# Earlier start for second-pass accumulations, split weight loads, remainder rows of the adjacency on the Pool DMA queue, and a reordered Scalar loop

A Trainium2 kernel in raw Bass, reviewed for correctness before it was run.

## The reference

~~~python
import numpy as np
import jax
import jax.numpy as jnp
def _softmax(x, axis=-1):
    return jax.nn.softmax(x, axis=axis)
def _gelu(x):
    return jax.nn.gelu(x, approximate=True)
def _silu(x):
    return jax.nn.silu(x)
def _sigmoid(x):
    return jax.nn.sigmoid(x)
def _layernorm(x, axis=-1, eps=1e-05):
    m = jnp.mean(x, axis=axis, keepdims=True)
    v = jnp.var(x, axis=axis, keepdims=True)
    return (x - m) / jnp.sqrt(v + eps)
def _scatter_add(tgt, idx, src, axis=0):
    return tgt.at[idx].add(src)
def _segment_sum(src, seg, n):
    return jax.ops.segment_sum(src, seg, n)
kernel_name = 'mk_adj_resnorm_d1_adj_r2_8c29f2'
def setup_inputs(seed: int=0):
    np.random.seed(seed)
    _w = jnp.asarray
    def _rec_inputs():
        import jax
        import jax.numpy as jnp
        _gk = jax.random.key(seed)
        x = -0.000929 + 1 * jax.random.normal(jax.random.fold_in(_gk, 1), (1354, 128), jnp.float32)
        _a = jax.random.bernoulli(jax.random.fold_in(_gk, 2), 0.00295421, (1354, 1354))
        _af = _a.astype(jnp.float32)
        adj = _af
        return (x, adj)
    x, adj = _rec_inputs()
    def _L0_gnn_setup():
        import jax, jax.numpy as jnp
        import numpy as np
        N = 4096
        F_IN = 128
        FILTERS = 128
        EDGE_PROB = 0.004
        key = jax.random.key(seed)
        k_x, k_a, k_w1, k_w2, k_w3 = jax.random.split(key, 5)
        x = jax.random.normal(k_x, (N, F_IN), dtype=jnp.float32)
        A = (jax.random.uniform(k_a, (N, N)) < EDGE_PROB).astype(jnp.float32)
        scale = 1.0 / np.sqrt(F_IN)
        W1 = jax.random.normal(k_w1, (F_IN, FILTERS), dtype=jnp.float32) * scale
        W2 = jax.random.normal(k_w2, (F_IN, FILTERS), dtype=jnp.float32) * scale
        W3 = jax.random.normal(k_w3, (F_IN, FILTERS), dtype=jnp.float32) * scale
        return {'x': x, 'A': A, 'W1': W1, 'W2': W2, 'W3': W3}
    _L0_gnn_all = _L0_gnn_setup()
    _L0_gnn_in = {k: v for k, v in _L0_gnn_all.items() if k in ('W1', 'W2', 'W3')}
    del _L0_gnn_all
    return {'x': x, 'adj': adj, 'L0_gnn_W1': _L0_gnn_in['W1'], 'L0_gnn_W2': _L0_gnn_in['W2'], 'L0_gnn_W3': _L0_gnn_in['W3']}
def reference(x, adj, L0_gnn_W1, L0_gnn_W2, L0_gnn_W3):
    import jax
    import jax.numpy as jnp
    def _L0_gnn_ref(x, A, W1, W2, W3):
        import jax, jax.numpy as jnp
        import numpy as np
        N = 4096
        F_IN = 128
        FILTERS = 128
        EDGE_PROB = 0.004
        A2 = A @ A
        A3 = A2 @ A
        f1 = A @ x @ W1
        f2 = A2 @ x @ W2
        f3 = A3 @ x @ W3
        return (f1 + f2 + f3) / 3.0
    x = _layernorm(x + _L0_gnn_ref(x, adj, L0_gnn_W1, L0_gnn_W2, L0_gnn_W3), axis=-1)
    return x
_drawn_inputs = setup_inputs
def setup_inputs(seed=0):
    import zlib
    import numpy as np
    out = dict(_drawn_inputs(seed))
    spreads = {}
    factors = {}
    for name, (base, spread) in spreads.items():
        noise = np.random.default_rng([zlib.crc32(name.encode()), seed]).standard_normal(out[name].shape)
        drawn = base * np.exp(spread * noise) if base else spread * noise
        out[name] = jnp.asarray(drawn.astype(out[name].dtype))
    for name, factor in factors.items():
        out[name] = (out[name] * factor).astype(out[name].dtype)
    return out
~~~

## The kernel before

This version passed the check below.

~~~python
from contextlib import ExitStack
import concourse.bass as bass
from concourse import mybir
F32 = mybir.dt.float32
F32R = mybir.dt.float32r
BF16 = mybir.dt.bfloat16
U16 = mybir.dt.uint16
I32 = mybir.dt.int32
ALU = mybir.AluOpType
ACT = mybir.ActivationFunctionType
AX = mybir.AxisListType
P = 128
Q = 32
G = P // Q
EPS = 1e-5
LEAD = 2
WARM = 6
SLOTS = 4
def gnn_resnorm(nc: bass.Bass, x: bass.AP, adj: bass.AP, w1: bass.AP, w2: bass.AP, w3: bass.AP, out: bass.AP):
    N, F = x.shape
    T = -(-N // (G * Q))
    SPAN = T * Q
    TAIL = N - (G - 1) * SPAN
    TF = TAIL // Q
    REST = TAIL - TF * Q
    assert F == P and 0 < REST and TF < T
    with ExitStack() as ctx:
        def sb(name, shape, dt):
            return ctx.enter_context(nc.sbuf_tensor(name, shape, dt))
        def sem(name):
            return ctx.enter_context(nc.semaphore(name))
        a_nat = sb("a_nat", [P, T, G, SPAN], F32)
        NT = 2
        a_turned = sb("a_turned", [P, NT, T, P], F32)
        a_t = sb("a_t", [P, T, T, P], F32R)
        x_sb = sb("x_sb", [P, T, F], F32)
        x_t = sb("x_t", [P, T, 2, P], F32R)
        w_sb = sb("w_sb", [P, 3, F], F32)
        w_pair = sb("w_pair", [P, 3, 2, F], F32R)
        v_even = sb("v_even", [P, T, 2, F], F32R)
        v_odd = sb("v_odd", [P, T, 2, F], F32R)
        v = [v_even, v_odd, v_even]
        ident = sb("ident", [P, P], F32)
        ones = sb("ones", [P, 1], F32)
        warm = sb("warm", [P, 512], BF16)
        eps = sb("eps", [P, 1], F32)
        t0_sb = sb("t0_sb", [P, 2, 2, F], F32)
        u0_sb = sb("u0_sb", [P, 2, 2, F], F32)
        t_sb = sb("t_sb", [P, SLOTS, F], F32)
        u_sb = sb("u_sb", [P, SLOTS, F], F32)
        y_sb = sb("y_sb", [P, T, F], F32)
        stats = sb("stats", [P, T, 6], F32)
        moments = sb("moments", [P, T, 2], F32)
        std = sb("std", [P, T], F32)
        rstd = sb("rstd", [P, T], F32)
        shift = sb("shift", [P, T], F32)
        low_out = sb("low_out", [P, G * SPAN], BF16)
        low_sum = sb("low_sum", [P, T], F32)
        low_all = sb("low_all", [P, 1], F32)
        flag = sb("flag", [1, 1], I32)
        g_factor = [sb(f"g_factor{i}", [P, T, F], F32) for i in range(2)]
        g_xt = sb("g_xt", [P, 2, P], F32R)
        a_stage = a_turned[:, 0, :, :]
        a_rows = a_turned[:, 1, :, :].rearrange("p s m -> p (s m)")
        bank = [ctx.enter_context(nc.psum_tensor(f"bank{i}", [P, 512], F32)) for i in range(8)]
        xt_ps, v0_ps = bank[0:2], bank[2:4]
        XB = 4
        XG = [(a, min(a + XB, T)) for a in range(0, T, XB)]
        VG = [(a, min(a + 2, T)) for a in range(0, T, 2)]
        def bank_of(n):
            return 4 + n % 4 if n < T else (n - T) % 8
        last_user = {}
        previous = []
        for n in range(3 * T):
            previous.append(last_user.get(bank_of(n)))
            last_user[bank_of(n)] = n
        order = []
        AHEAD = 4
        begun = [0] * AHEAD
        for t in range(T):
            order.append((t, 0, T))
            i = t - (T - 1 - AHEAD)
            if 0 <= i < AHEAD:
                begun[i] = t - 1
                order.append((T + i, 0, begun[i]))
        order += [(T + i, begun[i], T - 1) for i in range(AHEAD)]
        order += [(T + i, T - 1, T) for i in range(AHEAD)]
        order += [(n, 0, T) for n in range(T + AHEAD, 2 * T)]
        order += [(2 * T + i, 0, T - 1) for i in range(2)]
        order += [(2 * T + i, T - 1, T) for i in range(2)]
        order += [(n, 0, T) for n in range(2 * T + 2, 3 * T)]
        early = {1: 0, 4: 1}
        early_store = {2: 0, 5: 1}
        act_checks = dict(zip((T + 1, T + 3, T + 5, T + 7, 2 * T, 2 * T + 2), range(0, T, 2)))
        dve_checks = dict(zip((T, T + 2, T + 4, T + 6, T + 8), range(1, T, 2)))
        verdict = 2 * T + 4
        assert len(act_checks) + len(dve_checks) == T and len(early) == LEAD and max(early) < len(VG)
        warm_ready, ident_ready, pads_ready, columns_ready, consts_ready = map(
            sem, ("warm_ready", "ident_ready", "pads_ready", "columns_ready", "consts_ready"))
        x_in, w_in, w_high, w_ready = map(sem, ("x_in", "w_in", "w_high", "w_ready"))
        a_in = [sem(f"a_in{t}") for t in range(T)]
        xt_done, xt_high, xt_ready = map(sem, ("xt_done", "xt_high", "xt_ready"))
        v0_done, v0_part, v0_sum, v0_high, v0_ready = map(sem, ("v0_done", "v0_part", "v0_sum", "v0_high", "v0_ready"))
        at_turned, at_ready = map(sem, ("at_turned", "at_ready"))
        mm_done, part_ready, sum_ready, high_ready, low_ready = map(
            sem, ("mm_done", "part_ready", "sum_ready", "high_ready", "low_ready"))
        lowsum_act, lowsum_dve, lowall_ready, flag_done, flag_ready = map(sem, ("lowsum_act", "lowsum_dve", "lowall_ready", "flag_done", "flag_ready"))
        stats_ready, mom_ready, std_ready, rstd_ready, shift_ready, y_ready, out_done = map(
            sem, ("stats_ready", "mom_ready", "std_ready", "rstd_ready", "shift_ready", "y_ready", "out_done"))
        g_rows, g_at, g_x, g_mm, g_part, g_sum = map(sem, ("g_rows", "g_at", "g_x", "g_mm", "g_part", "g_sum"))
        x_dmas = []
        for g in range(G):
            e = T if g < G - 1 else TF
            x_dmas.append((x_sb[g * Q:(g + 1) * Q, 0:e, :],
                           x[g * SPAN:g * SPAN + e * Q, :].rearrange("(t c) f -> c t f", c=Q)))
        x_dmas.append((x_sb[(G - 1) * Q:(G - 1) * Q + REST, TF, :], x[N - REST:N, :]))
        def a_dmas(t):
            got = []
            for g in range(G):
                w = SPAN if g < G - 1 else TAIL
                hs = G if t < TF else G - 1
                rows = bass.AP(tensor=adj.tensor, offset=adj.offset + t * Q * N + g * SPAN,
                               ap=[[N, Q], [SPAN * N, hs], [1, w]])
                got.append((a_nat[g * Q:(g + 1) * Q, t, 0:hs, 0:w], rows))
                if t == TF:
                    got.append((a_nat[g * Q:g * Q + REST, t, G - 1, 0:w],
                                adj[N - REST:N, g * SPAN:g * SPAN + w]))
            return got
        out_dmas = []
        for a, b in ((0, 5), (5, TF)):
            for g in range(G):
                out_dmas.append((b, out[g * SPAN + a * Q:g * SPAN + b * Q, :].rearrange("(t c) f -> c t f", c=Q),
                                 y_sb[g * Q:(g + 1) * Q, a:b, :]))
        out_dmas.append((TF + 1, out[N - REST:N, :], y_sb[(G - 1) * Q:(G - 1) * Q + REST, TF, :]))
        for t in range(TF, T):
            rows = bass.AP(tensor=out.tensor, offset=out.offset + t * Q * F, ap=[[SPAN * F, G - 1], [F, Q], [1, F]])
            out_dmas.append((t + 1, rows, y_sb[0:(G - 1) * Q, t, :]))
        def low_words(t):
            return a_nat[:, t, :, :].rearrange("p h j -> p (h j)").bitcast(U16)[:, 0:2 * G * SPAN:2]
        block = ctx.enter_context(nc.Block())
        @block.sync
        def _(sp):
            for dst, src in x_dmas:
                if dst.shape[0] == REST:
                    sp.wait_ge(pads_ready, 1)
                sp.dma_start(dst, src).then_inc(x_in, 16)
            for t in range(T):
                for dst, src in a_dmas(t):
                    if dst.shape[0] == REST:
                        sp.wait_ge(pads_ready, 2)
                    sp.dma_start(dst, src).then_inc(a_in[t], 16)
            for need, dst, src in out_dmas:
                sp.wait_ge(y_ready, need)
                sp.dma_start(dst, src).then_inc(out_done, 16)
            sp.wait_ge(flag_ready, 1)
            general = sp.value_load(flag[0:1, 0:1], min_val=0, max_val=1)
            with sp.If(general > 0):
                sp.wait_ge(y_ready, 2 * T)
                for _, dst, src in out_dmas:
                    sp.dma_start(dst, src).then_inc(out_done, 16)
                sp.wait_ge(out_done, 32 * len(out_dmas))
            sp.wait_ge(out_done, 16 * len(out_dmas))
        @block.gpsimd
        def _(pool):
            nc.gpsimd.memset(x_sb[(G - 1) * Q:, TF:, :], 0.0).then_inc(pads_ready, 1)
            pool.wait_ge(pads_ready, 1)
            nc.gpsimd.memset(ident[:], 0.0).then_inc(ident_ready, 1)
            pool.wait_ge(ident_ready, 1)
            nc.gpsimd.affine_select(out=ident[:], in_=ident[:], compare_op=ALU.not_equal, fill=1.0, base=0,
                                    pattern=[[-1, P]], channel_multiplier=1).then_inc(ident_ready, 1)
            pool.wait_ge(ident_ready, 2)
            nc.gpsimd.memset(a_nat[:, TF:, G - 1, :], 0.0).then_inc(pads_ready, 1)
            pool.wait_ge(pads_ready, 2)
            pool.wait_ge(w_high, 1)
            nc.gpsimd.tensor_tensor(w_pair[:, :, 1, :], w_sb[:, :, :], w_pair[:, :, 0, :].bitcast(F32),
                                    ALU.subtract).then_inc(w_ready, 1)
            for i, (a, b) in enumerate(VG):
                pool.wait_ge(v0_high, i + 1)
                nc.gpsimd.tensor_tensor(v[0][:, a:b, 1, :], u0_sb[:, i % 2, 0:b - a, :], v[0][:, a:b, 0, :].bitcast(F32),
                                        ALU.subtract).then_inc(v0_ready, 1)
            for n in range(2 * T):
                p, t = divmod(n, T)
                pool.wait_ge(high_ready, n + 1)
                nc.gpsimd.tensor_tensor(v[p + 1][:, t, 1, :], u_sb[:, n % SLOTS, :], v[p + 1][:, t, 0, :].bitcast(F32),
                                        ALU.subtract).then_inc(low_ready, 1)
        @block.scalar
        def _(act):
            for i, w in ((2, w3), (1, w2), (0, w1)):
                act.dma_start(w_sb[:, i, :], w).then_inc(w_in, 16)
            def store_at(t):
                act.wait_ge(at_turned, t + 1)
                nc.scalar.activation(a_t[:, t, :, :], a_turned[:, t % NT, :, :], ACT.Copy).then_inc(at_ready, 1)
            def check_low(t):
                if t:
                    act.wait_ge(lowsum_act, t // 2)
                nc.scalar.activation(low_out[:, :], low_words(t), ACT.Copy,
                                     accum_out=low_sum[:, t:t + 1]).then_inc(lowsum_act, 1)
            act.wait_ge(consts_ready, 1)
            nc.scalar.activation(std[:, 0:1], eps[:, :], ACT.Sqrt)
            act.wait_ge(w_in, 48)
            nc.scalar.activation(w_pair[:, :, 0, :], w_sb[:, :, :], ACT.Copy).then_inc(w_high, 1)
            for i, (a, b) in enumerate(XG):
                act.wait_ge(xt_done, i + 1)
                nc.scalar.activation(x_t[:, a:b, 0, :], xt_ps[i % 2][:, 0:(b - a) * P].rearrange("p (t n) -> p t n", n=P),
                                     ACT.Copy).then_inc(xt_high, 1)
            def part0(i):
                a, b = VG[i]
                ps = v0_ps[i % 2][:, 0:(b - a) * 2 * F].rearrange("p (t h f) -> p t h f", h=2, f=F)
                act.wait_ge(v0_done, i + 1)
                if i >= 2:
                    act.wait_ge(v0_sum, i - 1)
                nc.scalar.activation(t0_sb[:, i % 2, 0:b - a, :], ps[:, :, 1, :], ACT.Copy).then_inc(v0_part, 1)
            def high0(i):
                a, b = VG[i]
                act.wait_ge(v0_sum, i + 1)
                nc.scalar.activation(v[0][:, a:b, 0, :], u0_sb[:, i % 2, 0:b - a, :], ACT.Copy).then_inc(v0_high, 1)
            part0(0)
            for i in range(len(VG)):
                if i + 1 < len(VG):
                    part0(i + 1)
                high0(i)
                if i in early_store:
                    store_at(early_store[i])
            def part(n):
                act.wait_ge(mm_done, n + 1)
                if n >= SLOTS:
                    act.wait_ge(sum_ready, n - SLOTS + 1)
                nc.scalar.activation(t_sb[:, n % SLOTS, :], bank[bank_of(n)][:, F:2 * F], ACT.Copy).then_inc(part_ready, 1)
            def high(n):
                p, t = divmod(n, T)
                act.wait_ge(sum_ready, n + 1)
                if p == 1:
                    act.wait_ge(mm_done, T)
                nc.scalar.activation(v[p + 1][:, t, 0, :], u_sb[:, n % SLOTS, :], ACT.Copy).then_inc(high_ready, 1)
            for n in range(2 * T):
                part(n)
                if n in act_checks:
                    check_low(act_checks[n])
                high(n)
                if n + LEAD < T:
                    store_at(n + LEAD)
            def root(n):
                t = n % T
                act.wait_ge(mom_ready, n + 1)
                nc.scalar.activation(std[:, t:t + 1], moments[:, t, 1:2], ACT.Sqrt, bias=eps[:, :]).then_inc(std_ready, 1)
            def normalise(n):
                t = n % T
                act.wait_ge(shift_ready, n + 1)
                nc.scalar.activation(y_sb[:, t, :], y_sb[:, t, :], ACT.Identity, bias=shift[:, t:t + 1],
                                     scale=rstd[:, t:t + 1]).then_inc(y_ready, 1)
            for t in range(T):
                root(t)
                if 2 * T + t in act_checks:
                    check_low(act_checks[2 * T + t])
                if t >= 1:
                    normalise(t - 1)
            normalise(T - 1)
            act.wait_ge(flag_ready, 1)
            general = act.value_load(flag[0:1, 0:1], min_val=0, max_val=1)
            with act.If(general > 0):
                for t in range(T):
                    root(T + t)
                    normalise(T + t)
        @block.vector
        def _(dve):
            nc.vector.memset(warm[:], 0.0).then_inc(warm_ready, 1)
            nc.vector.memset(eps[:], EPS).then_inc(consts_ready, 1)
            nc.vector.memset(ones[:], 1.0).then_inc(consts_ready, 1)
            nc.vector.memset(a_nat[(G - 1) * Q:, 0:TF, :, TAIL:], 0.0).then_inc(columns_ready, 1)
            nc.vector.memset(a_nat[(G - 1) * Q:, TF:, 0:G - 1, TAIL:], 0.0).then_inc(columns_ready, 1)
            def turn_a(t):
                dve.wait_ge(a_in[t], 16 * len(a_dmas(t)))
                dve.wait_ge(pads_ready, 2)
                dve.wait_ge(columns_ready, 2)
                if t >= NT:
                    dve.wait_ge(at_ready, t - NT + 1)
                nc.vector.transpose(a_turned[:, t % NT, :, :].rearrange("p s (h r) -> p h s r", r=Q),
                                    a_nat[:, t, :, :].rearrange("p h (s c) -> p h s c", c=Q)).then_inc(at_turned, 1)
            for i, (a, b) in enumerate(XG):
                dve.wait_ge(xt_high, i + 1)
                nc.vector.tensor_tensor(x_t[:, a:b, 1, :], xt_ps[i % 2][:, 0:(b - a) * P].rearrange("p (t n) -> p t n", n=P),
                                        x_t[:, a:b, 0, :].bitcast(F32), ALU.subtract).then_inc(xt_ready, 1)
            for i, (a, b) in enumerate(VG):
                ps = v0_ps[i % 2][:, 0:(b - a) * 2 * F].rearrange("p (t h f) -> p t h f", h=2, f=F)
                dve.wait_ge(v0_part, i + 1)
                if i >= 2:
                    dve.wait_ge(v0_ready, i - 1)
                nc.vector.tensor_tensor(u0_sb[:, i % 2, 0:b - a, :], ps[:, :, 0, :], t0_sb[:, i % 2, 0:b - a, :],
                                        ALU.add).then_inc(v0_sum, 1)
                if i in early:
                    turn_a(early[i])
            def add_up(n):
                dve.wait_ge(part_ready, n + 1)
                if n >= SLOTS:
                    dve.wait_ge(low_ready, n - SLOTS + 1)
                nc.vector.tensor_tensor(u_sb[:, n % SLOTS, :], bank[bank_of(n)][:, 0:F], t_sb[:, n % SLOTS, :], ALU.add
                                        ).then_inc(sum_ready, 1)
            for n in range(2 * T):
                if n + LEAD < T and n == 0:
                    turn_a(LEAD)
                add_up(n)
                if n + LEAD + 1 < T:
                    turn_a(n + LEAD + 1)
                if n in dve_checks:
                    t = dve_checks[n]
                    nc.vector.tensor_reduce(low_sum[:, t:t + 1], low_words(t), AX.X, ALU.max).then_inc(lowsum_dve, 1)
            def invert(n):
                t = n % T
                dve.wait_ge(std_ready, n + 1)
                nc.vector.reciprocal(rstd[:, t:t + 1], std[:, t:t + 1]).then_inc(rstd_ready, 1)
            def find_shift(n):
                t = n % T
                dve.wait_ge(rstd_ready, n + 1)
                nc.vector.scalar_tensor_tensor(shift[:, t:t + 1], moments[:, t, 0:1], -1.0, rstd[:, t:t + 1],
                                               ALU.mult, ALU.mult).then_inc(shift_ready, 1)
            for t in range(T):
                n = 2 * T + t
                ps = bank[bank_of(n)]
                dve.wait_ge(mm_done, n + 1)
                dve.wait_ge(sum_ready, n - SLOTS + 1)
                nc.vector.scalar_tensor_tensor(t_sb[:, n % SLOTS, :], ps[:, F:2 * F], 1.0 / 3.0, x_sb[:, t, :],
                                               ALU.mult, ALU.add).then_inc(part_ready, 1)
                if t >= 1:
                    invert(t - 1)
                dve.wait_ge(part_ready, n + 1)
                nc.vector.scalar_tensor_tensor(y_sb[:, t, :], ps[:, 0:F], 1.0 / 3.0, t_sb[:, n % SLOTS, :],
                                               ALU.mult, ALU.add).then_inc(sum_ready, 1)
                if t >= 1:
                    find_shift(t - 1)
                dve.wait_ge(sum_ready, n + 1)
                nc.vector.bn_stats(stats[:, t, :], y_sb[:, t, :]).then_inc(stats_ready, 1)
                dve.wait_ge(stats_ready, t + 1)
                nc.vector.bn_aggr(moments[:, t, :], stats[:, t, :]).then_inc(mom_ready, 1)
                if n == verdict:
                    dve.wait_ge(lowsum_act, len(act_checks))
                    dve.wait_ge(lowsum_dve, len(dve_checks))
                    nc.vector.tensor_reduce(low_all[:], low_sum[:], AX.X, ALU.add).then_inc(lowall_ready, 1)
                if n == verdict + 2:
                    dve.wait_ge(flag_done, 1)
                    nc.vector.tensor_scalar(flag[:], bank[bank_of(verdict + 1)][0:1, 511:512], 1.0, None, ALU.min
                                            ).then_inc(flag_ready, 1)
            invert(T - 1)
            find_shift(T - 1)
            general = dve.value_load(flag[0:1, 0:1], min_val=0, max_val=1)
            with dve.If(general > 0):
                dve.wait_ge(out_done, 16 * len(out_dmas))
                nc.vector.memset(low_all[:], 0.0).then_inc(g_sum, 1)
                for q in range(4):
                    with dve.Fori(0, T) as t:
                        m = q * T + t
                        if q < 3:
                            nc.vector.tensor_copy(g_xt[:, :, :], x_t[:, bass.ds(t, 1), :, :].rearrange(
                                "p o h n -> p (o h) n").bitcast(F32)).then_inc(g_x, 1)
                        if q >= 1:
                            nc.vector.tensor_copy(a_rows, a_nat[:, bass.ds(t, 1), :, :].rearrange("p o h j -> p (o h j)")
                                                  ).then_inc(g_rows, 1)
                            dve.wait_ge(g_rows, m - T + 1)
                            nc.vector.transpose(a_stage.rearrange("p s (h r) -> p h s r", r=Q),
                                                a_rows.rearrange("p (h s c) -> p h s c", h=G, c=Q)).then_inc(g_at, 1)
                        dve.wait_ge(g_mm, m + 1)
                        if q < 3:
                            nc.vector.tensor_copy(t_sb[:, 0, :], bank[0][:, F:2 * F]).then_inc(g_part, 1)
                            dve.wait_ge(g_part, m + 1)
                            nc.vector.tensor_tensor(g_factor[q % 2][:, bass.ds(t, 1), :].rearrange("p o f -> p (o f)"),
                                                    bank[0][:, 0:F], t_sb[:, 0, :], ALU.add).then_inc(g_sum, 1)
                        else:
                            nc.vector.scalar_tensor_tensor(y_sb[:, bass.ds(t, 1), :].rearrange("p o f -> p (o f)"),
                                                           bank[0][:, 0:F], 1.0 / 3.0,
                                                           x_sb[:, bass.ds(t, 1), :].rearrange("p o f -> p (o f)"),
                                                           ALU.mult, ALU.add).then_inc(g_sum, 1)
                dve.wait_ge(g_sum, 4 * T + 1)
                for t in range(T):
                    nc.vector.bn_stats(stats[:, t, :], y_sb[:, t, :]).then_inc(stats_ready, 1)
                    dve.wait_ge(stats_ready, T + t + 1)
                    nc.vector.bn_aggr(moments[:, t, :], stats[:, t, :]).then_inc(mom_ready, 1)
                    invert(T + t)
                    find_shift(T + t)
        @block.tensor
        def _(pe):
            pe.wait_ge(warm_ready, 1)
            for i in range(WARM):
                nc.tensor.matmul(bank[4 + i % 4][:, :], warm[:, 0:P], warm[:, :], start=True, stop=True)
            pe.wait_ge(ident_ready, 2)
            pe.wait_ge(pads_ready, 1)
            pe.wait_ge(x_in, 16 * len(x_dmas))
            def transpose_x(i):
                a, b = XG[i]
                if i >= 2:
                    pe.wait_ge(xt_ready, i - 1)
                for k in range(a, b):
                    mm = nc.tensor.transpose(xt_ps[i % 2][:, (k - a) * P:(k - a + 1) * P], x_sb[:, k, :], ident[:])
                mm.then_inc(xt_done, 1)
            def times_w(ps, t, w, stop):
                nc.tensor.matmul(ps, x_t[:, t, 0, :], w_pair[:, w, :, :].rearrange("p h f -> p (h f)"), start=True, stop=False)
                return nc.tensor.matmul(ps, x_t[:, t, 1, :], w_pair[:, w, :, :].rearrange("p h f -> p (h f)"),
                                        start=False, stop=stop)
            transpose_x(0)
            transpose_x(1)
            pe.wait_ge(w_ready, 1)
            for i, (a, b) in enumerate(VG):
                if i == 1:
                    transpose_x(2)
                pe.wait_ge(xt_ready, (b - 1) // XB + 1)
                if i >= 2:
                    pe.wait_ge(v0_sum, i - 1)
                for t in range(a, b):
                    mm = times_w(v0_ps[i % 2][:, (t - a) * 2 * F:(t - a + 1) * 2 * F], t, 2, True)
                mm.then_inc(v0_done, 1)
            factor_waits = [0] * 3
            for n, s0, s1 in order:
                p, t = divmod(n, T)
                ps = bank[bank_of(n)][:, 0:2 * F]
                if s0 == 0:
                    if previous[n] is not None:
                        pe.wait_ge(sum_ready, previous[n] + 1)
                    elif n >= T:
                        pe.wait_ge(v0_sum, len(VG))
                    if p < 2:
                        times_w(ps, t, 1 - p, False)
                if p == 0:
                    pe.wait_ge(at_ready, t + 1)
                for s in range(s0, s1):
                    if s >= factor_waits[p]:
                        factor_waits[p] = s + 1
                        if p == 0:
                            pe.wait_ge(v0_ready, s // 2 + 1)
                        else:
                            pe.wait_ge(low_ready, (p - 1) * T + s + 1)
                    mm = nc.tensor.matmul(ps, a_t[:, t, s, :], v[p][:, s, :, :].rearrange("p h f -> p (h f)"),
                                          start=(p == 2 and s == 0), stop=(s == T - 1))
                if s1 == T:
                    mm.then_inc(mm_done, 1)
                if n == verdict + 2:
                    pe.wait_ge(consts_ready, 2)
                    pe.wait_ge(lowall_ready, 1)
                    pe.wait_ge(sum_ready, verdict + 2)
                    nc.tensor.matmul(bank[bank_of(verdict + 1)][0:1, 511:512], low_all[:], ones[:],
                                     start=True, stop=True).then_inc(flag_done, 1)
            pe.wait_ge(flag_ready, 1)
            general = pe.value_load(flag[0:1, 0:1], min_val=0, max_val=1)
            with pe.If(general > 0):
                ps = bank[0]
                for q in range(4):
                    pe.wait_ge(g_sum, q * T + 1)
                    with pe.Fori(0, T) as t:
                        m = q * T + t
                        pe.wait_ge(g_sum, m + 1)
                        if q < 3:
                            pe.wait_ge(g_x, m + 1)
                            for h in range(2):
                                mm = nc.tensor.matmul(ps[:, 0:2 * F], g_xt[:, h, :],
                                                      w_pair[:, 2 - q, :, :].rearrange("p h f -> p (h f)"),
                                                      start=(h == 0), stop=(q == 0 and h == 1))
                        if q >= 1:
                            pe.wait_ge(g_at, m - T + 1)
                            for s in range(T):
                                mm = nc.tensor.matmul(ps[:, 0:F], a_stage[:, s, :], g_factor[(q - 1) % 2][:, s, :],
                                                      start=(q == 3 and s == 0), stop=(s == T - 1))
                        mm.then_inc(g_mm, 1)
_INS = ["x", "adj", "L0_gnn_W1", "L0_gnn_W2", "L0_gnn_W3"]
def kernel(**inputs):
    import numpy as _np
    import concourse.bacc as _bacc
    from concourse import mybir as _mybir
    from concourse.bass_utils import run_bass_kernel_spmd as _run
    nc = _bacc.Bacc("TRN2", target_bir_lowering=False, num_devices=1)
    arrays, args = {}, []
    for name in _INS:
        a = _np.ascontiguousarray(inputs[name])
        arrays[f"in_{name}_dram"] = a
        args.append(nc.dram_tensor(f"in_{name}_dram", a.shape, _mybir.dt.from_np(a.dtype), kind="ExternalInput").ap())
    shape = inputs["x"].shape
    args.append(nc.dram_tensor("out_0_dram", shape, _mybir.dt.float32, kind="ExternalOutput").ap())
    gnn_resnorm(nc, *args)
    r = _run(nc, [arrays], core_ids=[0])
    return r.results[0]["out_0_dram"]
~~~

## The change

The change shortens the start of the kernel and fills TensorE's idle time during the first pass. Up to four second-pass tiles now accumulate as soon as each factor row-block exists, limited by `SPARE`, and the W2 products of the first four tiles are issued during the v0 phase. W3 is loaded and split alone so that v0 can begin early, while W1, W2 and the ten-row remainder of `adj` travel on the Pool queue. ScalarE stores the next turned block before it rounds the current sum, so that TensorE gets its stationary operand sooner.

~~~diff
--- before.py
+++ after.py
@@ -75,15 +75,19 @@
             previous.append(last_user.get(bank_of(n)))
             last_user[bank_of(n)] = n
         order = []
         AHEAD = 4
+        SPARE = 7
         begun = [0] * AHEAD
         for t in range(T):
             order.append((t, 0, T))
-            i = t - (T - 1 - AHEAD)
-            if 0 <= i < AHEAD:
-                begun[i] = t - 1
-                order.append((T + i, 0, begun[i]))
+            left = SPARE
+            for i in range(AHEAD):
+                more = min(t - 1 - begun[i], left) if t < T - 1 else 0
+                if more > 0:
+                    order.append((T + i, begun[i], begun[i] + more))
+                    begun[i] += more
+                    left -= more
         order += [(T + i, begun[i], T - 1) for i in range(AHEAD)]
         order += [(T + i, T - 1, T) for i in range(AHEAD)]
         order += [(n, 0, T) for n in range(T + AHEAD, 2 * T)]
         order += [(2 * T + i, 0, T - 1) for i in range(2)]
@@ -96,9 +100,10 @@
         verdict = 2 * T + 4
         assert len(act_checks) + len(dve_checks) == T and len(early) == LEAD and max(early) < len(VG)
         warm_ready, ident_ready, pads_ready, columns_ready, consts_ready = map(
             sem, ("warm_ready", "ident_ready", "pads_ready", "columns_ready", "consts_ready"))
-        x_in, w_in, w_high, w_ready = map(sem, ("x_in", "w_in", "w_high", "w_ready"))
+        x_in, w3_in, w12_in, w_high, w_ready = map(sem, ("x_in", "w3_in", "w12_in", "w_high", "w_ready"))
+        a_rest_in = sem("a_rest_in")
         a_in = [sem(f"a_in{t}") for t in range(T)]
         xt_done, xt_high, xt_ready = map(sem, ("xt_done", "xt_high", "xt_ready"))
         v0_done, v0_part, v0_sum, v0_high, v0_ready = map(sem, ("v0_done", "v0_part", "v0_sum", "v0_high", "v0_ready"))
         at_turned, at_ready = map(sem, ("at_turned", "at_ready"))
@@ -112,21 +117,22 @@
         for g in range(G):
             e = T if g < G - 1 else TF
             x_dmas.append((x_sb[g * Q:(g + 1) * Q, 0:e, :],
                            x[g * SPAN:g * SPAN + e * Q, :].rearrange("(t c) f -> c t f", c=Q)))
-        x_dmas.append((x_sb[(G - 1) * Q:(G - 1) * Q + REST, TF, :], x[N - REST:N, :]))
+        x_dmas.insert(1, (x_sb[(G - 1) * Q:(G - 1) * Q + REST, TF, :], x[N - REST:N, :]))
         def a_dmas(t):
             got = []
             for g in range(G):
                 w = SPAN if g < G - 1 else TAIL
                 hs = G if t < TF else G - 1
                 rows = bass.AP(tensor=adj.tensor, offset=adj.offset + t * Q * N + g * SPAN,
                                ap=[[N, Q], [SPAN * N, hs], [1, w]])
                 got.append((a_nat[g * Q:(g + 1) * Q, t, 0:hs, 0:w], rows))
-                if t == TF:
-                    got.append((a_nat[g * Q:g * Q + REST, t, G - 1, 0:w],
-                                adj[N - REST:N, g * SPAN:g * SPAN + w]))
             return got
+        a_rest = []
+        for g in range(G):
+            w = SPAN if g < G - 1 else TAIL
+            a_rest.append((a_nat[g * Q:g * Q + REST, TF, G - 1, 0:w], adj[N - REST:N, g * SPAN:g * SPAN + w]))
         out_dmas = []
         for a, b in ((0, 5), (5, TF)):
             for g in range(G):
                 out_dmas.append((b, out[g * SPAN + a * Q:g * SPAN + b * Q, :].rearrange("(t c) f -> c t f", c=Q),
@@ -145,10 +151,8 @@
                     sp.wait_ge(pads_ready, 1)
                 sp.dma_start(dst, src).then_inc(x_in, 16)
             for t in range(T):
                 for dst, src in a_dmas(t):
-                    if dst.shape[0] == REST:
-                        sp.wait_ge(pads_ready, 2)
                     sp.dma_start(dst, src).then_inc(a_in[t], 16)
             for need, dst, src in out_dmas:
                 sp.wait_ge(y_ready, need)
                 sp.dma_start(dst, src).then_inc(out_done, 16)
@@ -170,11 +174,16 @@
                                     pattern=[[-1, P]], channel_multiplier=1).then_inc(ident_ready, 1)
             pool.wait_ge(ident_ready, 2)
             nc.gpsimd.memset(a_nat[:, TF:, G - 1, :], 0.0).then_inc(pads_ready, 1)
             pool.wait_ge(pads_ready, 2)
-            pool.wait_ge(w_high, 1)
-            nc.gpsimd.tensor_tensor(w_pair[:, :, 1, :], w_sb[:, :, :], w_pair[:, :, 0, :].bitcast(F32),
-                                    ALU.subtract).then_inc(w_ready, 1)
+            for i, w in enumerate((w1, w2)):
+                pool.dma_start(w_sb[:, i, :], w).then_inc(w12_in, 16)
+            for dst, src in a_rest:
+                pool.dma_start(dst, src).then_inc(a_rest_in, 16)
+            for i, (a, b) in enumerate(((2, 3), (0, 2))):
+                pool.wait_ge(w_high, i + 1)
+                nc.gpsimd.tensor_tensor(w_pair[:, a:b, 1, :], w_sb[:, a:b, :], w_pair[:, a:b, 0, :].bitcast(F32),
+                                        ALU.subtract).then_inc(w_ready, 1)
             for i, (a, b) in enumerate(VG):
                 pool.wait_ge(v0_high, i + 1)
                 nc.gpsimd.tensor_tensor(v[0][:, a:b, 1, :], u0_sb[:, i % 2, 0:b - a, :], v[0][:, a:b, 0, :].bitcast(F32),
                                         ALU.subtract).then_inc(v0_ready, 1)
@@ -184,10 +193,9 @@
                 nc.gpsimd.tensor_tensor(v[p + 1][:, t, 1, :], u_sb[:, n % SLOTS, :], v[p + 1][:, t, 0, :].bitcast(F32),
                                         ALU.subtract).then_inc(low_ready, 1)
         @block.scalar
         def _(act):
-            for i, w in ((2, w3), (1, w2), (0, w1)):
-                act.dma_start(w_sb[:, i, :], w).then_inc(w_in, 16)
+            act.dma_start(w_sb[:, 2, :], w3).then_inc(w3_in, 16)
             def store_at(t):
                 act.wait_ge(at_turned, t + 1)
                 nc.scalar.activation(a_t[:, t, :, :], a_turned[:, t % NT, :, :], ACT.Copy).then_inc(at_ready, 1)
             def check_low(t):
@@ -196,14 +204,16 @@
                 nc.scalar.activation(low_out[:, :], low_words(t), ACT.Copy,
                                      accum_out=low_sum[:, t:t + 1]).then_inc(lowsum_act, 1)
             act.wait_ge(consts_ready, 1)
             nc.scalar.activation(std[:, 0:1], eps[:, :], ACT.Sqrt)
-            act.wait_ge(w_in, 48)
-            nc.scalar.activation(w_pair[:, :, 0, :], w_sb[:, :, :], ACT.Copy).then_inc(w_high, 1)
+            act.wait_ge(w3_in, 16)
+            nc.scalar.activation(w_pair[:, 2, 0, :], w_sb[:, 2, :], ACT.Copy).then_inc(w_high, 1)
             for i, (a, b) in enumerate(XG):
                 act.wait_ge(xt_done, i + 1)
                 nc.scalar.activation(x_t[:, a:b, 0, :], xt_ps[i % 2][:, 0:(b - a) * P].rearrange("p (t n) -> p t n", n=P),
                                      ACT.Copy).then_inc(xt_high, 1)
+            act.wait_ge(w12_in, 32)
+            nc.scalar.activation(w_pair[:, 0:2, 0, :], w_sb[:, 0:2, :], ACT.Copy).then_inc(w_high, 1)
             def part0(i):
                 a, b = VG[i]
                 ps = v0_ps[i % 2][:, 0:(b - a) * 2 * F].rearrange("p (t h f) -> p t h f", h=2, f=F)
                 act.wait_ge(v0_done, i + 1)
@@ -235,11 +245,11 @@
             for n in range(2 * T):
                 part(n)
                 if n in act_checks:
                     check_low(act_checks[n])
-                high(n)
                 if n + LEAD < T:
                     store_at(n + LEAD)
+                high(n)
             def root(n):
                 t = n % T
                 act.wait_ge(mom_ready, n + 1)
                 nc.scalar.activation(std[:, t:t + 1], moments[:, t, 1:2], ACT.Sqrt, bias=eps[:, :]).then_inc(std_ready, 1)
@@ -268,9 +278,11 @@
             nc.vector.memset(ones[:], 1.0).then_inc(consts_ready, 1)
             nc.vector.memset(a_nat[(G - 1) * Q:, 0:TF, :, TAIL:], 0.0).then_inc(columns_ready, 1)
             nc.vector.memset(a_nat[(G - 1) * Q:, TF:, 0:G - 1, TAIL:], 0.0).then_inc(columns_ready, 1)
             def turn_a(t):
-                dve.wait_ge(a_in[t], 16 * len(a_dmas(t)))
+                dve.wait_ge(a_in[t], 16 * G)
+                if t == TF:
+                    dve.wait_ge(a_rest_in, 16 * len(a_rest))
                 dve.wait_ge(pads_ready, 2)
                 dve.wait_ge(columns_ready, 2)
                 if t >= NT:
                     dve.wait_ge(at_ready, t - NT + 1)
@@ -405,8 +417,12 @@
                     pe.wait_ge(v0_sum, i - 1)
                 for t in range(a, b):
                     mm = times_w(v0_ps[i % 2][:, (t - a) * 2 * F:(t - a + 1) * 2 * F], t, 2, True)
                 mm.then_inc(v0_done, 1)
+                if 1 <= i <= 4:
+                    if i == 1:
+                        pe.wait_ge(w_ready, 2)
+                    times_w(bank[bank_of(i - 1)][:, 0:2 * F], i - 1, 1, False)
             factor_waits = [0] * 3
             for n, s0, s1 in order:
                 p, t = divmod(n, T)
                 ps = bank[bank_of(n)][:, 0:2 * F]
@@ -414,9 +430,9 @@
                     if previous[n] is not None:
                         pe.wait_ge(sum_ready, previous[n] + 1)
                     elif n >= T:
                         pe.wait_ge(v0_sum, len(VG))
-                    if p < 2:
+                    if 4 <= n < 2 * T:
                         times_w(ps, t, 1 - p, False)
                 if p == 0:
                     pe.wait_ge(at_ready, t + 1)
                 for s in range(s0, s1):
~~~

## The check

The check is the build for the chip, then a run in the instruction-level simulator with its race detector on. The run must end, and the outputs must be finite and agree with the reference within bounds. The ways it can end:

A. it passes
B. a data race: two accesses to the same memory (SBUF, PSUM or DRAM) that nothing orders, a PSUM bank conflict among them
C. a semaphore race: a wait that different increments can meet, or an increment or clear that is not ordered with a wait and can change what the wait sees
D. deadlock or hang: instructions wait on each other for ever, whether the build finds the cycle, the simulator stops, or the run times out
E. NaN or inf turns up in an output or on the way
F. wrong values: finite, but they differ from the reference by more than the check allows
G. a read of memory that was never written or still holds another tile's data, or an access out of bounds
H. the build refuses the kernel: no space, an operand or instruction that the hardware rules do not allow, or a check of the builder such as low-precision accumulation
I. the chip stops the program with an error

## The review, before the run

Sizes: N=1354, T=11, SPAN=352, TAIL=298, TF=9, REST=10; VG has 6 groups and XG has 3.

**Order list.** For t=2..9, `min(t - 1 - begun[i], left)` is 1 for each of four tiles. That uses 4 of the 7 spare, so `begun` equals t-1 after each trip and ends at 8. No early piece reaches `s1 == T`. Tiles then run 8..10 and 10..11, every s occurs once, and `mm_done` still rises in order 0..10, 11..14, and so on, as `part(n)` assumes.

**Deadlock, the place deserving least trust.** After tile t, TensorE waits `low_ready` ≥ t-1.
- That needs Pool's step t-2, hence `high(t-2)`, which now follows `store_at(t)`.
- `store_at(t)` needs `turn_a(t)`, which VectorE runs after `add_up(t-3)` (for t=2, before `add_up(0)`). It also needs `at_ready` ≥ t-1, given by `store_at(t-2)`.
- `add_up(t-3)` needs `part(t-3)` and an older `low_ready`. `part(t-2)` needs `mm_done` t-1, already given.
- Nothing in this chain needs a later TensorE instruction, so there is no cycle.

**Startup waits.** TensorE waits `w_ready` 2 at i==1.
- Pool's second split needs `w_high` 2, which ScalarE gives after `xt_done` 3 and `w12_in` 32.
- `transpose_x(2)`, the source of `xt_done` 3, is issued at the top of i==1, before that wait. It needs only `xt_ready` 1.
- `w_ready` 1 needs `w3_in`, VectorE's `consts_ready` 1 and Pool's constants. Pool issues its DMAs before any wait on `w_high`. No cycle.

**PSUM.**
- The moved `times_w(bank[bank_of(i - 1)]...)` covers n=0..3 in banks 4..7. Only the warm-up matmuls, which nobody reads, used those banks before.
- `if 4 <= n < 2 * T` skips exactly those four tiles, so each still opens with one `start=True` and weight index 1.
- Tiles 11..14 open in banks 0..3 after `v0_sum` 6. By then VectorE has finished with `v0_ps` and, earlier in its program, with `xt_ps`. ScalarE's reads precede through `v0_part` and `xt_high`.
- At most one group is open per bank, so no `first_mm` clears another group's bits (the Trainium skill, "PSUM — Partial Sum Buffer").
- Tiles 4..10 still wait `sum_ready` of the previous user.

**Operands of the moved products.** They read `x_t` blocks 0..3, covered by `xt_ready` ≥ 1, and `w_pair[:, 1]`, covered by `w_ready` 2. The v0 products read only `w_pair[:, 2]`, disjoint from the later writes to 0:2.

**Weights.** `enumerate((w1, w2))` fills slots 0 and 1, and W3 keeps slot 2. The wait for 32 covers both DMAs. Pool's read of `w_sb` is ordered by DMA, then ScalarE's wait, then `w_high`.

**Remainder of `adj`.**
- Pool waits `pads_ready` 2 after the memset of `a_nat[:, TF:, G - 1, :]` before issuing `a_rest`.
- `turn_a(9)` waits `a_rest_in` 64, which is four DMAs of 16.
- Each `a_in[t]` gets exactly four DMAs, matching `16 * G`.
- Removing SP's wait is safe, because its remaining blocks at t≥9 touch only h 0..2.
- Later `check_low` reads follow through `at_turned`, or on VectorE itself.

**x loads.** The remainder DMA moves to position 1 and keeps its `pads_ready` wait. The total is still 5×16, and TensorE waits for all of it.

**Reused buffers.** `u_sb`, `t_sb` and `a_turned` guards are unchanged. `high` in pass 1 still waits `mm_done` 11 before overwriting `v_even`. Early pass-1 pieces read only `v_odd`, behind `low_ready` s+1.

**Build.** No new SBUF buffers are added. The total is about 210,200 bytes per partition, under the roughly 208 KiB left after the descriptor scratch that the Trainium skill ("SBUF — State Buffer") describes, so the first Pool DMAs fit. They are plain fp32 copies with matching shapes. Semaphores number about 55.

**Numerics.** Each tile's accumulation order is the same: x·W first, then s ascending. Results should match the previous version.

Chances: A 90%, B 3%, C 1%, D 3%, E 0.5%, F 1%, G 0.5%, H 1%, I 0%.
Forecast: A

## The result

The version failed with a data race.

~~~text
RaceCondition: Single-core race (core 0)
READ(a_t) without proper synchronization with prior op WRITE(a_t) which is Activation instruction #26, but this READ is only synchronized with Activation instructions through #24.
Prior Instruction I-286 : ACT Activation wait:S[at_turned]>=4 out=[dt.float32r@a_t_set+4224:[[15488, 128], [1, 1408]]] in=[dt.float32@a_turned_set+1408:[[2816, 128], [1, 1408]], 0, 1, 0] func=ActivationFunctionType.Copy  update:S[at_ready]++1
Current Instruction I-1173 :  PE Matmult out=[dt.float32@bank3_set:[[512, 128], [1, 256]]] in=[dt.float32r@v_odd_set:[[2816, 128], [1, 256]], dt.float32r@a_t_set+4224:[[15488, 128], [1, 128]]] start_tensor_calc=False stop_tensor_calc=False tile_size=(128, 128) tile_position=(0, 0) 
~~~

## The repair

A later version passed the same check. Against the failing version:

~~~diff
--- before.py
+++ after.py
@@ -14,7 +14,7 @@
 G = P // Q
 EPS = 1e-5
 LEAD = 2
-WARM = 6
+WARM = 10
 SLOTS = 4
 def gnn_resnorm(nc: bass.Bass, x: bass.AP, adj: bass.AP, w1: bass.AP, w2: bass.AP, w3: bass.AP, out: bass.AP):
     N, F = x.shape
@@ -82,7 +82,7 @@
             order.append((t, 0, T))
             left = SPARE
             for i in range(AHEAD):
-                more = min(t - 1 - begun[i], left) if t < T - 1 else 0
+                more = min(t - 1 - begun[i], left) if i <= t < T - 1 else 0
                 if more > 0:
                     order.append((T + i, begun[i], begun[i] + more))
                     begun[i] += more
@@ -93,12 +93,12 @@
         order += [(2 * T + i, 0, T - 1) for i in range(2)]
         order += [(2 * T + i, T - 1, T) for i in range(2)]
         order += [(n, 0, T) for n in range(2 * T + 2, 3 * T)]
-        early = {1: 0, 4: 1}
-        early_store = {2: 0, 5: 1}
+        early = {2: 1}
+        early_store = {0: 0, 3: 1}
         act_checks = dict(zip((T + 1, T + 3, T + 5, T + 7, 2 * T, 2 * T + 2), range(0, T, 2)))
         dve_checks = dict(zip((T, T + 2, T + 4, T + 6, T + 8), range(1, T, 2)))
         verdict = 2 * T + 4
-        assert len(act_checks) + len(dve_checks) == T and len(early) == LEAD and max(early) < len(VG)
+        assert len(act_checks) + len(dve_checks) == T and len(early) + 1 == LEAD and max(early) < len(VG)
         warm_ready, ident_ready, pads_ready, columns_ready, consts_ready = map(
             sem, ("warm_ready", "ident_ready", "pads_ready", "columns_ready", "consts_ready"))
         x_in, w3_in, w12_in, w_high, w_ready = map(sem, ("x_in", "w3_in", "w12_in", "w_high", "w_ready"))
@@ -179,10 +179,6 @@
                 pool.dma_start(w_sb[:, i, :], w).then_inc(w12_in, 16)
             for dst, src in a_rest:
                 pool.dma_start(dst, src).then_inc(a_rest_in, 16)
-            for i, (a, b) in enumerate(((2, 3), (0, 2))):
-                pool.wait_ge(w_high, i + 1)
-                nc.gpsimd.tensor_tensor(w_pair[:, a:b, 1, :], w_sb[:, a:b, :], w_pair[:, a:b, 0, :].bitcast(F32),
-                                        ALU.subtract).then_inc(w_ready, 1)
             for i, (a, b) in enumerate(VG):
                 pool.wait_ge(v0_high, i + 1)
                 nc.gpsimd.tensor_tensor(v[0][:, a:b, 1, :], u0_sb[:, i % 2, 0:b - a, :], v[0][:, a:b, 0, :].bitcast(F32),
@@ -288,10 +284,19 @@
                     dve.wait_ge(at_ready, t - NT + 1)
                 nc.vector.transpose(a_turned[:, t % NT, :, :].rearrange("p s (h r) -> p h s r", r=Q),
                                     a_nat[:, t, :, :].rearrange("p h (s c) -> p h s c", c=Q)).then_inc(at_turned, 1)
+            def w_low(i):
+                a, b = ((2, 3), (0, 2))[i]
+                dve.wait_ge(w_high, i + 1)
+                nc.vector.tensor_tensor(w_pair[:, a:b, 1, :], w_sb[:, a:b, :], w_pair[:, a:b, 0, :].bitcast(F32),
+                                        ALU.subtract).then_inc(w_ready, 1)
+            w_low(0)
             for i, (a, b) in enumerate(XG):
                 dve.wait_ge(xt_high, i + 1)
                 nc.vector.tensor_tensor(x_t[:, a:b, 1, :], xt_ps[i % 2][:, 0:(b - a) * P].rearrange("p (t n) -> p t n", n=P),
                                         x_t[:, a:b, 0, :].bitcast(F32), ALU.subtract).then_inc(xt_ready, 1)
+                if i == 1:
+                    turn_a(0)
+            w_low(1)
             for i, (a, b) in enumerate(VG):
                 ps = v0_ps[i % 2][:, 0:(b - a) * 2 * F].rearrange("p (t h f) -> p t h f", h=2, f=F)
                 dve.wait_ge(v0_part, i + 1)
~~~

## Which parts matter

Each of these was run through the same check:

- only the part of the repair at lines 17 to 17 (from `WARM = 6`) of the failing version: failed with a data race, as before
- only the part of the repair at lines 85 to 85 (from `more = min(t - 1 - begun[i], left) if t < T - 1 else 0`) of the failing version: passed the check
- only the part of the repair at lines 96 to 97 (from `early = {1: 0, 4: 1}`) of the failing version: was refused by the build ("AssertionError:  /   line 490, in kernel: gnn_resnorm(nc, *args) /   line 101, in gnn_resnorm: assert len(act_checks) + len(dve_checks) == T and len(early) == LEAD and max(early) < len(VG)")
- only the part of the repair at lines 101 to 101 (from `assert len(act_checks) + len(dve_checks) == T and len(early) == LEAD a`) of the failing version: was refused by the build ("AssertionError:  /   line 490, in kernel: gnn_resnorm(nc, *args) /   line 101, in gnn_resnorm: assert len(act_checks) + len(dve_checks) == T and len(early) + 1 == LEAD and max(early) < len(VG)")
- only the part of the repair at lines 182 to 185 (from `for i, (a, b) in enumerate(((2, 3), (0, 2))):`) of the failing version: deadlocked ("DeadlockException: Deadlock detected! / simulate(): machine quiescent with 25 timeline(s) still parked — deadlock: /   core 0 I-103: parked on SemWait { wait: SyncWait { sync_type: semaphore, id: 147, ant_name: Some("y_ready"), wait_mode: sem_ge_imm, wait_value: Some(5), wait_reg: None }, receive_overhead_ns: 0 }")
- only the part of the repair at lines 291 to 295 (from `for i, (a, b) in enumerate(XG):`) of the failing version: failed with a data race ("RaceCondition: Single-core race (core 0) / WRITE(w_pair) without proper synchronization with prior op WRITE(w_pair) which is DVE instruction #6, but this WRITE is only synchronized with DVE instructions through #2. / Prior Instruction I-532 : DVE TensorTensor wait:S[w_high]>=1 out=[dt.float32r@w_pair_set+640:[[768, 128], [1, 128]]] in=[dt.float32@w_sb_set+256:[[384, 128], [1, 128]], dt.float32@w_pair_set+512:[[768, 128], [1, 128]]] op=AluOpType.subtract  update:S[w_ready]++1")

## Why

The fault lies in the new order list: `more = min(t - 1 - begun[i], left) if t < T - 1 else 0`. It limits second-pass pieces by the factor, since `t - 1` counts row-blocks of `v_odd`, but not by the stationary operand. The matmul reads both, `a_t[:, t, s, :]` and `v[p][:, s, :, :]`. In the matmul loop, only `if p == 0:` leads to `pe.wait_ge(at_ready, t + 1)`. A second-pass tile therefore has no wait of its own for `a_t`. It relies on an earlier first-pass entry having waited far enough.

With T = 11, the trip t=2 appends (2, 0, 11). Every `begun[i]` is 0, so `more` is min(1, left) = 1 for each i. The entries (11, 0, 1), (12, 0, 1), (13, 0, 1) and (14, 0, 1) follow, and (3, 0, 11) comes only after them. Tile 14 is p=1, t=3, so it reads `a_t[:, 3, 0, :]`. The highest `at_ready` wait on TensorE by then is tile 2's wait for 3. The wait for 4 stands in the next entry. Tiles 11 to 13 need blocks 0 to 2, which that wait covers.

The message agrees.
- `a_t_set+4224` is 3 × 1408, block 3, s=0.
- `bank3` is bank_of(14) = (14 − 11) % 8, and the moving operand is the start of `v_odd`.
- The writer waits `at_turned` >= 4, so it is `store_at(3)`.
- The latest ScalarE instruction ordered before the read is `high(0)`, reached through Pool and `low_ready` 1. ScalarE then runs `part(1)` and `store_at(3)`, so the write lies two instructions later, which fits #24 and #26.

The kernel before let tile T+i begin only at t = 6+i, when TensorE had already waited `at_ready` for t+1. Block i was then always covered, although no line said so.

The curing line is `more = min(t - 1 - begun[i], left) if i <= t < T - 1 else 0`. With i ≤ t, tile t's wait for `at_ready` t+1 precedes the piece in TensorE's own program and covers block i. Tile 14 now starts after tile 3, with `more` = min(2, 4) = 2. By t=3 every `begun[i]` equals t−1 = 2, as in the failing version. Run alone, this line passed, and it supplies a real ordering rather than hiding the read.

By reading, the other lines do not bear on this race: none of them adds an `at_ready` wait before the read. `WARM` alone left the data race. The `early` tables and the assert fail the build when only one of them changes. Removing Pool's W subtraction alone deadlocked, because nothing then increments `w_ready`, on which TensorE waits before its v0 loop. SP's output loop, parked on `y_ready`, stands downstream of that. Adding only the VectorE part, which holds `w_low` and an extra `turn_a(0)`, left two engines writing the same halves of `w_pair`, and the run stopped on that race. The removal on Pool and `w_low` are halves of one move, so neither run tells anything about `a_t`.

The swap of `store_at(n + LEAD)` and `high(n)` is not the cause by reading. With `high` first, `store_at(3)` would still follow everything TensorE had waited for. No run isolated the swap. It stays in the passing version.

The evidence does not settle how wrong the result would have been if the read had beaten the write. A separate `at_ready` wait for second-pass pieces would supply the same ordering (not run).

## On a chip

Yes, it could do harm: if TensorE reached the piece before `store_at(3)` finished, tile 14 would accumulate a product with whatever `a_t` block 3 held before, and no wait would prevent it. This rests on the code and on the Trainium skill's "Trainium Architecture — The Big Picture", which says that engines run in parallel and synchronise only through semaphores. Whether the read would really arrive first is not shown.

## The review in hindsight

The review worked out the order list correctly, including that at t=2 each of four tiles gets one block. It then closed the matter with "Early pass-1 pieces read only `v_odd`, behind `low_ready` s+1." That holds for the factor, but not for all that the pieces read: the same matmul has `a_t[:, t, s, :]` as its stationary operand. `a_t` appears under no buffer heading in the review, and its semaphore `at_ready` was named only as a link in the deadlock chain.

The lines to set side by side were `if p == 0:` with `pe.wait_ge(at_ready, t + 1)`, and the entry (14, 0, 1) placed before (3, 0, 11). For the four new pieces at t=2, block index i against the last `at_ready` waited gives 0, 1, 2, 3 against a wait of 3, which covers blocks 0 to 2 only.

The checks of `mm_done` order, PSUM banks, W splits and remainder DMAs are not contradicted by the runs, since the version with only line 85 repaired passed and keeps those parts. The review named the deadlock chain as the least trusted place, while the risk lay in how early the reordered pieces read.

## What to carry to other kernels

When work is moved earlier in an engine's program, list every operand of the moved instruction and find, for each, the wait that precedes it in the new position. A wait made only under a condition, such as for the first pass, may have covered later passes merely because they used to come late. Compare the block index each moved piece reads with the highest value that its engine has already waited for on the semaphore of that block's writer, starting with the earliest trip and the largest index.
